# Gated cross-attention followed by a gated routed-and-shared-expert feed-forward with residuals

A Trainium2 kernel in raw Bass, and a series of changes to it. Each change is traced through the code, then its result is given.

The kernel runs in two phases on five engines that are ordered only by semaphores. `phase1` is a software pipeline over 32 batches: one step loads the batch after `bl`, projects `bl`, computes values for `bv`, row maxima for `bm`, scores and softmax for `be`, and the normalised output projection for `bf`, with SBUF operands rotating through three buffers. The eight PSUM banks are divided by use: row scores, score units, the value product, and three banks `D0`, `D1` and `D2` that several projections and transposes share in turn. `phase2` takes the 25 token tiles in seven groups through layer norm, routing, the up and down matmuls and accumulation into `y`, with two alternating buffers. Loads and stores go through the sync engine's queue, and the last attention step already issues the first two feed-forward slots.

## The inputs

The reference program's inputs, by name, type and shape:

~~~text
x: float32 [32, 100, 256]
ctx_1024: float32 [32, 361, 256]
g_xattn: float32 [1]
g_ffn: float32 [1]
L0_xattn_Wq: float32 [256, 256]
L0_xattn_bq: float32 [256]
L0_xattn_Wk: float32 [256, 256]
L0_xattn_bk: float32 [256]
L0_xattn_Wv: float32 [256, 256]
L0_xattn_bv: float32 [256]
L0_xattn_Wo: float32 [256, 256]
L0_xattn_bo: float32 [256]
L0_ffn_gate_weight: float32 [8, 256]
L0_ffn_gate_bias: float32 [8]
L0_ffn_up_weights: float32 [8, 128, 256]
L0_ffn_down_weights: float32 [8, 256, 128]
L0_ffn_shared_up_weight: float32 [512, 256]
L0_ffn_shared_down_weight: float32 [256, 512]
~~~

## The kernel

This version passes the check below. Parts that the changes do not touch are left out, as marked.

~~~python
from contextlib import ExitStack
import concourse.bass as bass
from concourse import mybir
F32 = mybir.dt.float32
BF16 = mybir.dt.bfloat16
F32R = mybir.dt.float32r
ALU = mybir.AluOpType
ACT = mybir.ActivationFunctionType
AX_X = mybir.AxisListType.X
B, SQ, SK, E = 32, 100, 361, 256
H, D = 16, 16
CI = E // 128
TOK = B * SQ
NE, HID, SHARED = 8, 128, 512
NJ = NE + SHARED // HID
EPS = 1e-5
SCALE = float(D) ** -0.5
ROUTED_SCALE = 2.5
K_PARTS = (0, 1, 2, 0, 1, 0)
Q_PARTS = (0, 0, 0, 1, 1, 2)
ROWS = 6 * D
MROWS = ROWS + 2
KT = 121
KSTEP = 120
NT = 3
HPU = 4
UNITS = H // HPU * NT
DV = 2 * D
GT = 4
TILES = TOK // 128
GROUPS = -(-TILES // GT)
SETS = NE + 1
LN_STATS, LN_NORM, LN_T = 3, 4, 5
ROUTER_OPS = 19
def unit(u):
    return u // NT, u % NT
def upto(per, b, extra=0):
    n = per * b + extra
    return min(n, per * B) if isinstance(n, int) else n
def wait(eng, sem, value):
    if not (isinstance(value, int) and value <= 0):
        eng.wait_ge(sem, value)
class At:
    def __init__(self, k, c):
        self.k, self.c = k, c
        self.buf = c % 3
        self.round = k + c // 3
        self.n = k * 3 + c
    def __add__(self, d):
        return At(self.k, self.c + d)
def build(nc, x, ctx_t, g_x, g_f, wq, bq, wk, bk, wv, bv, wo, bo, gate_t, gate_b, up_t, down_t, sup_t, sdown_t, out):
    kscr = nc.dram_tensor("kscr", [B, 3, E, SK], BF16, kind="Internal").ap()
    qscr = nc.dram_tensor("qscr", [B, 3, E, SQ], BF16, kind="Internal").ap()
    x2scr = nc.dram_tensor("x2scr", [TOK, E], F32, kind="Internal").ap()
    with ExitStack() as ctx:
        def sb(name, shape, dt=F32):
            return ctx.enter_context(nc.sbuf_tensor(name, shape, dt))
        def sem(name):
            return ctx.enter_context(nc.semaphore(name))
        psum = ctx.enter_context(nc.psum_tensor("psum", [128, 8, 512], F32))
        ident = sb("ident", [128, 128])
        wq_s, wk_s, wv_s, wo_s = (sb(n, [128, CI, E]) for n in ("wq_s", "wk_s", "wv_s", "wo_s"))
        bq_s, bk_s = sb("bq_s", [128, 2]), sb("bk_s", [128, 2])
        bv_s, bo_s, gbo = sb("bv_s", [SQ, E]), sb("bo_s", [SQ, E]), sb("gbo", [SQ, E])
        up_s = sb("up_s", [128, CI, NJ * HID])
# ... lines 66 to 84 left out
        mrow = sb("mrow", [H, 2, SQ], BF16)
        probs = sb("probs", [128, UNITS, HPU * SQ])
        pvt = sb("pvt", [128, HPU * SQ])
        rden = sb("rden", [SQ, H])
# ... lines 89 to 100 left out
        spare = probs[:].rearrange("p u n -> p (u n)")
        n_y, n_h = 2 * GT * E, GT * 128
        y = spare[:, 0:n_y].rearrange("p (a t e) -> p a t e", a=2, t=GT)
        relu = spare[:, n_y:n_y + 2 * n_h].rearrange("p (a n) -> p a n", a=2)
        spare_v = vs[:].rearrange("p b t h d -> p (b t h d)")
        sq = spare_v[:, 0:2 * n_h].rearrange("p (a n) -> p a n", a=2)
        with ExitStack() as early:
            def sb1(name, shape, dt=F32):
                return early.enter_context(nc.sbuf_tensor(name, shape, dt))
            kp = sb1("kp", [128, 3, 3, 2, SK], BF16)
            ctxt = sb1("ctxt", [128, 3, CI, SK])
            kf, kr = sb1("kf", [128, 2, SK]), sb1("kr", [128, 2, SK])
            ks_buf = {i: sb1(f"ks{i}", [128, H, SK], BF16) for i in (2, 0, 1)}
            ks = [ks_buf[i] for i in range(3)]
        up_hi, down_hi = sb("up_hi", [128, CI, NJ * HID], F32R), sb("down_hi", [128, NJ, E], F32R)
        up_lo, down_lo = sb("up_lo", [128, CI, NJ * HID], F32R), sb("down_lo", [128, NJ, E], F32R)
        sq_hi, sq_lo = sb("sq_hi", [128, 3, GT * 128], F32R), sb("sq_lo", [128, 3, GT * 128], F32R)
        cw = sb("cw", [128, 2, GT, NE])
        rt = sb("rt", [128, 12, GT, NE])
        big = sb("big", [128, 2, GT, NE, NE])
        consts = sem("consts")
        made = sem("made")
        fills = sem("fills")
        gates_ready = sem("gates_ready")
        gbo_ready = sem("gbo_ready")
        xl_in = [sem(f"xl_in{i}") for i in range(3)]
        stats_done, meanvar_ready, vareps_ready = sem("stats_done"), sem("meanvar_ready"), sem("vareps_ready")
        rstd_ready, xn_ready = sem("rstd_ready"), sem("xn_ready")
        xnt_mm, xnt_ready = sem("xnt_mm"), sem("xnt_ready")
        q_mm, q_ready, q_chain, qp_ready = sem("q_mm"), sem("q_ready"), sem("q_chain"), sem("qp_ready")
        qscr_out = [sem(f"qscr_out{i}") for i in range(3)]
        ctx_in = [sem(f"ctx_in{i}") for i in range(3)]
        xr_in = [sem(f"xr_in{i}") for i in range(3)]
        qs_in = [sem(f"qs_in{i}") for i in range(3)]
        ks_in = [sem(f"ks_in{i}") for i in range(3)]
        m_in = [sem(f"m_in{i}") for i in range(3)]
        kscr_out = [sem(f"kscr_out{i}") for i in range(3)]
        x2_out = [sem(f"x2_out{i}") for i in range(3)]
        k_mm, k_ready, kr_ready, k_chain, kp_ready = (
            sem("k_mm"), sem("k_ready"), sem("kr_ready"), sem("k_chain"), sem("kp_ready"))
        v_mm, v_ready = sem("v_mm"), sem("v_ready")
        row_mm, max_ready, mt_mm, mhi_ready, mrow_ready = (
# ... lines 143 to 156 left out
        norm_chain = sem("norm_chain")
        acc_ready = sem("acc_ready")
        y_out = [sem(f"y_out{i}") for i in range(2)]
        N_CONST = 18 * 16
        ROW_BANK, SCORE_BANK, PV_BANK, D0, D1, D2 = (0, 1), (2, 3), 4, 5, 6, 7
        LN_BANK, LOGIT_BANK, UP_BANK, DOWN_BANK = 0, 1, (2, 3), (4, 6)
        def phase1(eng, do, before={}):
            def edge(s):
                before.get(s, lambda: None)()
                do(*(At((s + d) // 3, (s + d) % 3) if 0 <= s + d < B else None for d in (3, 2, 1, 0, -1)))
            loops = (B - 4) // 3 + 1
            for s in range(-3, 3):
                edge(s)
            with eng.Fori(1, loops - 1) as k:
                for c in range(3):
                    do(*(At(k, c + d) for d in (3, 2, 1, 0, -1)))
            for s in range(3 * (loops - 1), B + 1):
                edge(s)
        def first_of(g):
            return (0, 2)[g] if isinstance(g, int) and g < 2 else g * GT - 3
        def tiles_of(g):
            return g + 2 if isinstance(g, int) and g < 2 else GT
        def phase2(eng, ffn):
            ffn((0, 0, 0), (1, 1, 0))
            ffn((1, 1, 0), (2, 0, 1))
            with eng.Fori(0, 2) as k:
                ffn((k * 2 + 2, 0, k + 1), (k * 2 + 3, 1, k + 1))
                ffn((k * 2 + 3, 1, k + 1), (k * 2 + 4, 0, k + 2))
            ffn((6, 0, 3), None)
        FIRST_SLOTS = {3: 0, 7: 1}
        def slots_left(g):
            return range(len(FIRST_SLOTS) if isinstance(g, int) and g == 0 else 0, NJ)
        block = ctx.enter_context(nc.Block())
        @block.sync
        def _(sp):
# ... lines 192 to 197 left out
            ):
                sp.dma_start(dst[:], src).then_inc(consts, 16)
            for half in range(2):
                sp.dma_start(bq_s[:, half:half + 1], bq.rearrange("(a p o) -> a p o", p=128, o=1)[half]).then_inc(consts, 16)
                sp.dma_start(bk_s[:, half:half + 1], bk.rearrange("(a p o) -> a p o", p=128, o=1)[half]).then_inc(consts, 16)
            for n, g in enumerate((g_x, g_f)):
                sp.dma_start(g_raw[:, n:n + 1], g.partition_broadcast(128)).then_inc(consts, 16)
# ... lines 205 to 208 left out
            def load_ahead(b):
                wait(sp, v_mm, NT * (b.n - 2))
                sp.dma_start(ctxt[:, b.buf], ctx_t[b.n].rearrange("(c p) n -> p c n", p=128)).then_inc(ctx_in[b.buf], 16)
                wait(sp, xn_ready, b.n - 2)
                sp.dma_start(xl[:, b.buf], x[bass.ds(b.n * SQ, SQ), :]).then_inc(xl_in[b.buf], 16)
            def step(bl, bv, bm, be, bf):
                if bl is not None and not (isinstance(bl.n, int) and bl.n + 1 >= B):
                    load_ahead(bl + 1)
                if bv is not None:
                    wait(sp, score_mm, UNITS * (bv.n - 2))
                    sp.wait_ge(kscr_out[bv.buf], (bv.round + 1) * 16)
                    kv = kscr[bv.n].rearrange("r (d h) k -> (r d) (h k)", h=H)
# ... lines 221 to 228 left out
                    sp.dma_start(xr[:, bm.buf], x[bass.ds(bm.n * SQ, SQ), :]).then_inc(xr_in[bm.buf], 16)
                if bl is not None:
                    sp.wait_ge(kp_ready, bl.n + 1)
                    sp.dma_start(kscr[bl.n].rearrange("r (a p) k -> p r a k", p=128), kp[:, bl.buf]).then_inc(kscr_out[bl.buf], 16)
                    sp.wait_ge(qp_ready, bl.n + 1)
                    sp.dma_start(qscr[bl.n].rearrange("r (a p) q -> p r a q", p=128), qp[:, bl.buf]).then_inc(qscr_out[bl.buf], 16)
                if bf is not None:
                    sp.wait_ge(x2_ready, bf.n + 1)
                    sp.dma_start(x2scr[bass.ds(bf.n * SQ, SQ), :], x2[:, bf.buf]).then_inc(x2_out[bf.buf], 16)
                if bm is not None:
                    sp.wait_ge(mrow_ready, bm.n + 1)
                    for r in range(2):
                        sp.dma_start(qs[ROWS + r:ROWS + r + 1, bm.buf], mrow[:, r, :]).then_inc(m_in[bm.buf], 16)
            x2_v = x2scr[first_of(2) * 128:TOK, :].rearrange("(g t p) e -> g p t e", t=GT, p=128)
            out_v = out[first_of(2) * 128:TOK, :].rearrange("(g t p) e -> g p t e", t=GT, p=128)
            def group_of(v, whole, g):
                if isinstance(g, int) and g < 2:
                    return whole[first_of(g) * 128:(first_of(g) + tiles_of(g)) * 128, :].rearrange("(t p) e -> p t e", p=128)
                return v[g - 2]
            def load_group(g, p, k):
                sp.dma_start(xin2[:, p, 0:tiles_of(g)], group_of(x2_v, x2scr, g)).then_inc(ln_in[p], 16)
            def load_first():
                for i in range(3):
                    sp.wait_ge(x2_out[i], 16 * len(range(i, -(-tiles_of(0) * 128 // SQ), 3)))
                load_group(0, 0, 0)
            def ffn(now, ahead):
                g, p, k = now
                if ahead:
                    load_group(*ahead)
                sp.wait_ge(acc_ready, (g + 1) * SETS)
                sp.dma_start(group_of(out_v, out, g), y[:, p, 0:tiles_of(g)]).then_inc(y_out[p], 16)
            load_ahead(At(0, 0))
            phase1(sp, step, {B - 3: load_first})
            for i in range(3):
                sp.wait_ge(x2_out[i], 16 * len(range(i, B, 3)))
            phase2(sp, ffn)
            for p in range(2):
                sp.wait_ge(y_out[p], 16 * len(range(p, GROUPS, 2)))
        @block.gpsimd
        def _(gp):
            nc.gpsimd.memset(ident[:], 0.0).then_inc(made, 1)
# ... lines 270 to 275 left out
            def make_rstd(mv, ve, rs, rows, n, inp, mid, outp, count):
                gp.wait_ge(inp, count)
                nc.gpsimd.tensor_tensor(ve, mv, eps_s[0:rows, 0:n], ALU.add).then_inc(mid, 1)
                gp.wait_ge(mid, count)
                nc.gpsimd.tensor_tensor(rs, ve, half_neg[0:rows, 0:n], ALU.pow).then_inc(outp, 1)
            gp.wait_ge(fills, 1)
            gp.wait_ge(gbo_ready, 1)
            def step(bl, bv, bm, be, bf):
                if bl is not None:
                    b = bl.buf
                    make_rstd(meanvar[:, b, 1:2], vareps[:, b:b + 1], rstd[:, b:b + 1], SQ, 1,
                              meanvar_ready, vareps_ready, rstd_ready, bl.n + 1)
                if bf is not None:
                    gp.wait_ge(att0_ready, bf.n + 1)
                    wait(gp, att_t_mm, bf.n)
                    nc.gpsimd.tensor_tensor(att[:], att0[:], bv_s[:], ALU.add).then_inc(att_ready, 1)
                if bl is not None:
                    gp.wait_ge(k_ready, 2 * bl.n + 2)
                    nc.gpsimd.tensor_tensor(kp[:, b, 1], kf[:], kp[:, b, 0], ALU.subtract).then_inc(k_chain, 1)
                    gp.wait_ge(kr_ready, bl.n + 1)
                    gp.wait_ge(k_chain, bl.n + 1)
                    nc.gpsimd.tensor_tensor(kp[:, b, 2], kr[:], kp[:, b, 1], ALU.subtract).then_inc(kp_ready, 1)
                    gp.wait_ge(q_ready, bl.n + 1)
                    nc.gpsimd.tensor_tensor(qp[:, b, 1], qf[:], qp[:, b, 0], ALU.subtract)
                    nc.gpsimd.tensor_tensor(qr[:], qf[:], qp[:, b, 0], ALU.subtract).then_inc(q_chain, 1)
                    gp.wait_ge(q_chain, bl.n + 1)
                    nc.gpsimd.tensor_tensor(qp[:, b, 2], qr[:], qp[:, b, 1], ALU.subtract).then_inc(qp_ready, 1)
                if be is not None:
                    gp.wait_ge(xr_in[be.buf], (be.round + 1) * 16)
                    wait(gp, x2_ready, be.n - 2)
                    wait(gp, x2_out[be.buf], be.round * 16)
                    nc.gpsimd.tensor_tensor(xb[:, be.buf], xr[:, be.buf], gbo[:], ALU.add).then_inc(xb_ready, 1)
            def ln(g, p, k, part):
                n = tiles_of(g)
                if part == "norm":
                    make_rstd(meanvar2[:, p, 0:n, 1], vareps2[:, p, 0:n], rstd2[:, p, 0:n], 128, n,
                              t_meanvar, t_vareps, t_rstd, g + 1)
                elif part in range(n):
                    at = slice(part * 128, (part + 1) * 128)
                    gp.wait_ge(t_xhi, first_of(g) + part + 1)
                    nc.gpsimd.tensor_tensor(xlo[:, p, :, at], xraw[:, :, at], xhi[:, p, :, at],
                                            ALU.subtract).then_inc(t_xlo, 1)
            def square_lo(g, p, k, j):
                n = tiles_of(g) * 128
                gp.wait_ge(hi_ready, g * NJ + j + 1)
                nc.gpsimd.tensor_tensor(sq_lo[:, j % 3, 0:n], sq[:, j % 2, 0:n], sq_hi[:, j % 3, 0:n],
                                        ALU.subtract).then_inc(lo_ready, 1)
            def ffn(now, ahead):
                for j in range(NJ):
                    if j + 2 < NJ:
                        square_lo(*now, j + 2)
                    elif ahead:
                        square_lo(*ahead, j + 2 - NJ)
                    if ahead and j == LN_STATS:
                        ln(*ahead, "norm")
                    if ahead and 0 <= j - LN_T < GT:
                        ln(*ahead, j - LN_T)
# ... lines 333 to 336 left out
            phase2(gp, ffn)
        @block.scalar
        def _(act):
            act.wait_ge(consts, N_CONST)
            nc.scalar.activation(g_tanh[:], g_raw[:], ACT.Tanh).then_inc(gates_ready, 1)
            act.wait_ge(fills, 3)
            def exp_unit(be, i):
                act.wait_ge(score_mm, UNITS * be.n + i + 1)
                wait(act, pv_mm, UNITS * (be.n - 1) + i + 1)
                nc.scalar.activation(probs[0:KT, i], psum[0:KT, SCORE_BANK[i % 2], 0:HPU * SQ], ACT.Exp,
                                     scale=SCALE).then_inc(exp_ready, 1)
            def split_first(full, part, bank, bias, done):
                nc.scalar.activation(full, bank, ACT.Identity, bias=bias)
                ins = nc.scalar.activation(part, bank, ACT.Identity, bias=bias)
                if done is not None:
                    ins.then_inc(done, 1)
            def step(bl, bv, bm, be, bf):
                for i in range(H):
                    if not (bl or bv or bm or be) and i in FIRST_SLOTS:
                        slot((0, 0, 0), (1, 1, 0), FIRST_SLOTS[i])
                    if bl is not None and i < 2:
                        act.wait_ge(k_mm, 2 * bl.n + i + 1)
                        wait(act, kp_ready, bl.n)
                        wait(act, kscr_out[bl.buf], bl.round * 16)
                        split_first(kf[:, i], kp[:, bl.buf, 0, i], psum[:, (D0, D1)[i], 0:SK], bk_s[:, i:i + 1], k_ready)
                    if be is not None and 2 <= i < 2 + UNITS:
                        exp_unit(be, i - 2)
                    if bl is not None and i == 4:
                        act.wait_ge(xnt_mm, bl.n + 1)
                        wait(act, q_mm, bl.n)
                        nc.scalar.activation(xnt[:], psum[:, D2, 0:CI * SQ].rearrange("p (c q) -> p c q", c=CI),
                                             ACT.Copy).then_inc(xnt_ready, 1)
                    if bf is not None and i == 6:
                        act.wait_ge(att_t_mm, bf.n + 1)
                        wait(act, o_mm, bf.n)
                        nc.scalar.activation(att_t[:], psum[:, D0, 0:CI * SQ].rearrange("p (c q) -> p c q", c=CI),
                                             ACT.Copy).then_inc(att_t_ready, 1)
                    if bl is not None and i == 7:
                        act.wait_ge(q_mm, bl.n + 1)
                        wait(act, qp_ready, bl.n)
                        wait(act, qscr_out[bl.buf], bl.round * 16)
                        for half in range(2):
                            split_first(qf[:, half], qp[:, bl.buf, 0, half], psum[:, D2, half * SQ:(half + 1) * SQ],
                                        bq_s[:, half:half + 1], q_ready if half else None)
                if be is not None:
                    act.wait_ge(pv_mm, UNITS * (be.n + 1))
                    wait(act, pvt_mm, be.n)
                    nc.scalar.activation(pvt[:], psum[:, PV_BANK, 0:HPU * SQ], ACT.Copy).then_inc(pvt_ready, 1)
                if bv is not None:
                    for t in range(NT):
                        act.wait_ge(v_mm, NT * bv.n + t + 1)
                        wait(act, pv_mm, UNITS * (bv.n - 2))
                        nc.scalar.activation(vs[0:KT, bv.buf, t, :, 0:D],
                                             psum[0:KT, (D2, D1, D2)[t], 0:E].rearrange("p (h d) -> p h d", h=H),
                                             ACT.Copy).then_inc(v_ready, 1)
            def split_up():
                for i in range(3):
                    act.wait_ge(kscr_out[i], 16 * len(range(i, B, 3)))
                act.wait_ge(kp_ready, B)
                nc.scalar.activation(up_hi[:], up_s[:], ACT.Copy).then_inc(weights_hi, 1)
            def split_down():
                act.wait_ge(v_mm, NT * B)
                act.wait_ge(kp_ready, B)
                nc.scalar.activation(down_hi[:], down_s[:], ACT.Copy).then_inc(weights_hi, 1)
# ... lines 401 to 417 left out
            def square_hi(g, p, k, j):
                n = tiles_of(g) * 128
                act.wait_ge(up_mm, g * NJ + j + 1)
                nc.scalar.activation(relu[:, j % 2, 0:n], psum[:, UP_BANK[j % 2], 0:n], ACT.Relu).then_inc(relu_ready, 1)
                act.wait_ge(relu_ready, g * NJ + j + 1)
                wait(act, lo_ready, g * NJ + j - 1)
                nc.scalar.activation(sq[:, j % 2, 0:n], relu[:, j % 2, 0:n], ACT.Square)
                wait(act, down_mm, g * NJ + j - 2)
                nc.scalar.activation(sq_hi[:, j % 3, 0:n], relu[:, j % 2, 0:n], ACT.Square).then_inc(hi_ready, 1)
            def slot(now, ahead, j):
                if j + 2 < NJ:
                    square_hi(*now, j + 2)
                elif ahead:
                    square_hi(*ahead, j + 2 - NJ)
                if ahead and 0 <= j - LN_T < GT:
                    ln(*ahead, j - LN_T)
                if ahead and j == LN_T + GT:
                    ln(*ahead, "route")
            def ffn(now, ahead):
                for j in slots_left(now[0]):
                    slot(now, ahead, j)
# ... lines 439 to 443 left out
        def _(dve):
# ... lines 445 to 454 left out
            def aggregate(last, source, rows, seen, count):
                dve.wait_ge(seen, count)
                nc.vector.tensor_copy(carrier[0:rows], last)
                for out_ap, in_ap in source:
                    ins = nc.vector.bn_aggr(out_ap, in_ap)
                return ins
            def step(bl, bv, bm, be, bf):
                for h in range(H):
                    if bm is not None:
                        dve.wait_ge(row_mm, H * bm.n + h + 1)
                        if h == 0:
                            wait(dve, mt_mm, bm.n)
                        nc.vector.tensor_reduce(negmax[:, h:h + 1], psum[0:SQ, ROW_BANK[h % 2], 0:SK],
                                                axis=AX_X, op=ALU.max, negate=True).then_inc(max_ready, 1)
                    if bl is not None and h == 0:
                        b = bl.buf
                        dve.wait_ge(xl_in[b], (bl.round + 1) * 16)
                        nc.vector.bn_stats(stats[:, b], xl[:, b]).then_inc(stats_done, 1)
                        aggregate(stats[:, b, 0:1], [(meanvar[:, b], stats[:, b])], SQ, stats_done,
                                  bl.n + 1).then_inc(meanvar_ready, 1)
                    if bl is not None and h == 2:
                        dve.wait_ge(rstd_ready, bl.n + 1)
                        wait(dve, xnt_mm, bl.n)
                        nc.vector.tensor_scalar(xn[:], xl[:, b], meanvar[:, b, 0:1], rstd[:, b:b + 1],
                                                ALU.subtract, ALU.mult).then_inc(xn_ready, 1)
                    if bf is not None and h == 3:
                        pv = psum[0:SQ, D2, :].rearrange("p (h r) -> p h r", r=DV)
                        dve.wait_ge(pvt_mm, bf.n + 1)
                        nc.vector.reciprocal(rden[:], pv[:, :, D]).then_inc(rden_ready, 1)
                        dve.wait_ge(rden_ready, bf.n + 1)
                        wait(dve, att_ready, bf.n)
                        nc.vector.tensor_tensor(att0[:].rearrange("p (h d) -> p h d", h=H), pv[:, :, 0:D],
                                                rden[:].unsqueeze(2).broadcast_to([SQ, H, D]), ALU.mult).then_inc(att0_ready, 1)
                    if bl is not None and h == 4:
                        dve.wait_ge(k_ready, 2 * bl.n + 2)
                        wait(dve, kp_ready, bl.n)
                        nc.vector.tensor_tensor(kr[:], kf[:], kp[:, b, 0], ALU.subtract).then_inc(kr_ready, 1)
                    if bf is not None and h == 10:
                        dve.wait_ge(o_mm, bf.n + 1)
                        dve.wait_ge(xb_ready, bf.n + 1)
                        nc.vector.scalar_tensor_tensor(out=x2[:, bf.buf], in0=psum[0:SQ, D1, 0:E], scalar=g_tanh[0:SQ, 0:1],
                                                       in1=xb[:, bf.buf], op0=ALU.mult, op1=ALU.add).then_inc(x2_ready, 1)
                if bm is not None:
                    dve.wait_ge(mt_mm, bm.n + 1)
                    prev = bm + -1
                    wait(dve, m_in[prev.buf], (prev.round + 1) * 32)
                    nc.vector.tensor_copy(mrow[:, 0], psum[0:H, D0, 0:SQ]).then_inc(mhi_ready, 1)
                    dve.wait_ge(mhi_ready, bm.n + 1)
                    nc.vector.tensor_tensor(mrow[:, 1], psum[0:H, D0, 0:SQ], mrow[:, 0], ALU.subtract).then_inc(mrow_ready, 1)
            def route(g, p):
                n = tiles_of(g)
                done = [g * ROUTER_OPS]
                def link(ins):
                    done[0] = done[0] + 1
                    ins.then_inc(router, 1)
                    dve.wait_ge(router, done[0])
                esig, den, score, sfc = (rt[:, i, 0:n] for i in (0, 1, 2, 3))
                hi, lo, m1, m2 = (rt[:, i, 0:n, 0:4] for i in (4, 5, 6, 7))
# ... lines 513 to 546 left out
            def ln(g, p, k, part):
# ... lines 548 to 562 left out
                w, den = route(g, p)
                nc.vector.tensor_scalar(rt[:, 4, 0:n, 0:1], den[:, :, 0:1], 1e-20, None, ALU.add).then_inc(norm_chain, 1)
                dve.wait_ge(norm_chain, 3 * g + 1)
                nc.vector.reciprocal(rt[:, 5, 0:n, 0:1], rt[:, 4, 0:n, 0:1]).then_inc(norm_chain, 1)
                dve.wait_ge(norm_chain, 3 * g + 2)
                nc.vector.tensor_scalar(rt[:, 6, 0:n, 0:1], rt[:, 5, 0:n, 0:1], g_tanh[:, 1:2], None,
                                        ALU.mult).then_inc(norm_chain, 1)
                dve.wait_ge(norm_chain, 3 * g + 3)
                wait(dve, acc_ready, SETS * (g - 1))
                nc.vector.scalar_tensor_tensor(out=cw[:, p, 0:n], in0=w, scalar=ROUTED_SCALE,
                                               in1=rt[:, 6, 0:n, 0:1].broadcast_to([128, n, NE]),
                                               op0=ALU.mult, op1=ALU.mult).then_inc(cw_ready, 1)
            def weights_lo():
                dve.wait_ge(weights_hi, 2)
                dve.wait_ge(score_mm, UNITS * (B - 1))
                nc.vector.tensor_tensor(up_lo[:], up_s[:], up_hi[:], ALU.subtract).then_inc(lo_weights, 1)
                nc.vector.tensor_tensor(down_lo[:], down_s[:], down_hi[:], ALU.subtract).then_inc(lo_weights, 1)
            def accumulate(g, p, k, i):
                n = tiles_of(g)
                dve.wait_ge(down_mm, g * NJ + SHARED // HID + i)
                if i == 0:
                    wait(dve, y_out[p], k * 16)
                else:
                    wait(dve, acc_ready, g * SETS + i)
                bank = DOWN_BANK[(p + i) % 2]
                if i == 0:
                    for t in range(0, n, 2):
                        m = min(2, n - t)
                        ins = nc.vector.scalar_tensor_tensor(
                            out=y[:, p, t:t + m].rearrange("p t e -> p (t e)"), in0=psum[:, bank + t // 2, 0:m * E],
                            scalar=g_tanh[:, 1:2], in1=xin2[:, p, t:t + m].rearrange("p t e -> p (t e)"),
                            op0=ALU.mult, op1=ALU.add)
                else:
                    if i == 1:
                        dve.wait_ge(cw_ready, g + 1)
                    for t in range(n):
                        ins = nc.vector.scalar_tensor_tensor(
                            out=y[:, p, t], in0=psum[:, bank + t // 2, (t % 2) * E:(t % 2 + 1) * E],
                            scalar=cw[:, p, t, i - 1:i], in1=y[:, p, t], op0=ALU.mult, op1=ALU.add)
                ins.then_inc(acc_ready, 1)
            def ffn(now, ahead):
                for j in range(NJ):
                    if j == 0:
                        ln(*now, "route")
                    if j >= SHARED // HID:
                        accumulate(*now, j - SHARED // HID)
                    if ahead and j == LN_STATS:
                        ln(*ahead, "norm")
                    if ahead and j == LN_NORM:
                        ln(*ahead, "normalise")
                accumulate(*now, SETS - 1)
            phase1(dve, step, {B - 2: lambda: (ln(0, 0, 0, "norm"), ln(0, 0, 0, "normalise")), B - 1: weights_lo})
            phase2(dve, ffn)
        @block.tensor
        def _(pe):
# ... lines 618 to 621 left out
            def row_scores(b, h):
                wait(pe, max_ready, H * b.n + h - 1)
                if h == 0:
                    pe.wait_ge(qs_in[b.buf], (b.round + 1) * (6 * 16))
                    pe.wait_ge(ks_in[b.buf], (b.round + 1) * (3 * 16))
                mm(psum[0:SQ, ROW_BANK[h % 2], 0:SK], qs[0:ROWS, b.buf, h], ks[b.buf][0:ROWS, h],
                   start=True, stop=True).then_inc(row_mm, 1)
            def static(*values):
                return all(isinstance(v, int) for v in values)
            def k_proj(b, half):
                if half == 0:
                    pe.wait_ge(ctx_in[b.buf], (b.round + 1) * 16)
                    wait(pe, mrow_ready, upto(1, b.n - 2))
                    if static(b.n) and b.n <= 2:
                        wait(pe, k_ready, 2 * b.n - 1)
                else:
                    wait(pe, v_ready, upto(NT, b.n - 2, 2))
                    if static(b.n) and b.n <= 1:
                        wait(pe, k_ready, 2 * b.n)
                for c in range(CI):
                    ins = mm(psum[:, (D0, D1)[half], 0:SK], wk_s[:, c, half * 128:(half + 1) * 128], ctxt[:, b.buf, c],
                             start=(c == 0), stop=(c == CI - 1))
                ins.then_inc(k_mm, 1)
            def x_transpose(b):
                pe.wait_ge(xn_ready, b.n + 1)
                wait(pe, att0_ready, b.n - 3)
                if static(b.n) and b.n <= 3:
                    wait(pe, v_ready, NT * (b.n - 1))
                    wait(pe, q_ready, b.n)
                for c in range(CI):
                    ins = nc.tensor.transpose(psum[:, D2, c * SQ:(c + 1) * SQ], xn[:, c * 128:(c + 1) * 128], ident[0:SQ, 0:SQ])
                ins.then_inc(xnt_mm, 1)
            def q_proj(b):
                pe.wait_ge(xnt_ready, b.n + 1)
                for half in range(2):
                    for c in range(CI):
                        ins = mm(psum[:, D2, half * SQ:(half + 1) * SQ], wq_s[:, c, half * 128:(half + 1) * 128],
                                 xnt[:, c], start=(c == 0), stop=(c == CI - 1))
                ins.then_inc(q_mm, 1)
            def v_proj(b, t):
# ... lines 662 to 665 left out
                elif t == 1:
                    wait(pe, x2_ready, b.n - 2)
                    if static(b.n) and b.n <= 2:
                        pe.wait_ge(k_ready, 2 * b.n + 4)
                else:
                    pe.wait_ge(v_ready, NT * b.n + 1)
                for c in range(CI):
                    ins = mm(psum[0:KT, (D2, D1, D2)[t], 0:E], ctxt[:, b.buf, c, t * KSTEP:t * KSTEP + KT], wv_s[:, c],
                             start=(c == 0), stop=(c == CI - 1))
                ins.then_inc(v_mm, 1)
            def scores(b, u):
                wait(pe, exp_ready, UNITS * b.n + u - 1)
                if u == 0:
                    pe.wait_ge(m_in[b.buf], (b.round + 1) * 32)
                c, t = unit(u)
                for j in range(HPU):
                    h = c * HPU + j
                    ins = mm(psum[0:KT, SCORE_BANK[u % 2], j * SQ:(j + 1) * SQ], ks[b.buf][0:MROWS, h, t * KSTEP:t * KSTEP + KT],
                             qs[0:MROWS, b.buf, h], start=True, stop=True)
                ins.then_inc(score_mm, 1)
            def times_v(b, u):
                pe.wait_ge(exp_ready, UNITS * b.n + u + 1)
                if u == 0:
                    pe.wait_ge(v_ready, NT * (b.n + 1))
                    wait(pe, pvt_ready, b.n)
                c, t = unit(u)
                n = KT if t == NT - 1 else KSTEP
                for j in range(HPU):
                    ins = mm(psum[j * DV:(j + 1) * DV, PV_BANK, c * SQ:(c + 1) * SQ], vs[0:n, b.buf, t, c * HPU + j],
                             probs[0:n, u, j * SQ:(j + 1) * SQ], start=(t == 0), stop=(t == NT - 1))
                ins.then_inc(pv_mm, 1)
            def pv_transpose(b):
                pe.wait_ge(pvt_ready, b.n + 1)
                wait(pe, v_ready, upto(NT, b.n + 3))
                if static(b.n) and b.n + 2 >= B:
                    pe.wait_ge(att0_ready, b.n)
                for c in range(H // HPU):
                    ins = nc.tensor.transpose(psum[0:SQ, D2, c * 128:(c + 1) * 128], pvt[:, c * SQ:(c + 1) * SQ], ident[:])
                ins.then_inc(pvt_mm, 1)
            def att_transpose(b):
                pe.wait_ge(att_ready, b.n + 1)
                wait(pe, k_ready, upto(2, b.n + 4, 1))
                if static(b.n) and b.n + 4 >= B:
                    pe.wait_ge(mrow_ready, upto(1, b.n + 2))
                for c in range(CI):
                    ins = nc.tensor.transpose(psum[:, D0, c * SQ:(c + 1) * SQ], att[:, c * 128:(c + 1) * 128], ident[0:SQ, 0:SQ])
                ins.then_inc(att_t_mm, 1)
            def out_proj(b):
                pe.wait_ge(att_t_ready, b.n + 1)
                wait(pe, k_ready, upto(2, b.n + 4, 2))
                if static(b.n) and b.n + 4 >= B:
                    pe.wait_ge(v_ready, upto(NT, b.n + 2, 2))
                for c in range(CI):
                    ins = mm(psum[0:SQ, D1, 0:E], att_t[:, c], wo_s[:, c], start=(c == 0), stop=(c == CI - 1))
                ins.then_inc(o_mm, 1)
            def max_transpose(b):
                pe.wait_ge(max_ready, H * (b.n + 1))
                wait(pe, att_t_ready, b.n - 1)
                if static(b.n) and (b.n <= 1 or b.n + 2 >= B):
                    pe.wait_ge(k_ready, upto(2, b.n + 2, 1))
                nc.tensor.transpose(psum[0:H, D0, 0:SQ], negmax[:], ident[0:SQ, 0:SQ]).then_inc(mt_mm, 1)
            def step(bl, bv, bm, be, bf):
                for i in range(H):
                    if not (bl or bv or bm or be) and i in FIRST_SLOTS:
                        slot((0, 0, 0), (1, 1, 0), FIRST_SLOTS[i])
                    if bm is not None:
                        row_scores(bm, i)
                    if bl is not None and i < 2:
                        k_proj(bl, i)
                    if bf is not None and i == 2:
                        pv_transpose(bf)
                    if be is not None and 2 <= i < 2 + UNITS:
                        scores(be, i - 2)
                    if bl is not None and i == 4:
                        x_transpose(bl)
                    if bf is not None and i == 6:
                        att_transpose(bf)
                    if bl is not None and i == 7:
                        q_proj(bl)
                    if bf is not None and i == 9:
                        out_proj(bf)
                    if be is not None and 4 <= i < 4 + UNITS:
                        times_v(be, i - 4)
                if bv is not None:
                    v_proj(bv, 0)
                if bm is not None:
                    max_transpose(bm)
                if bv is not None:
                    v_proj(bv, 1)
                    v_proj(bv, 2)
            def ln(g, p, k, part):
                n = tiles_of(g)
                if part in range(n):
                    t = part
                    pe.wait_ge(t_xn, first_of(g) + t + 1)
                    wait(pe, t_xhi, first_of(g) + t)
                    for c in range(CI):
                        ins = nc.tensor.transpose(psum[:, LN_BANK, c * 128:(c + 1) * 128],
                                                  xn2[:, t, c * 128:(c + 1) * 128], ident[:])
                    ins.then_inc(t_xnt_mm, 1)
# ... lines 766 to 774 left out
            def up(g, p, k, j):
                if j == 0:
                    pe.wait_ge(t_xlo, first_of(g) + tiles_of(g))
                wait(pe, relu_ready, g * NJ + j - 1)
                n = tiles_of(g) * 128
                at = slice(j * HID, (j + 1) * HID)
                parts = [(w[:, c, at], v[:, p, c, 0:n]) for c in range(CI)
                         for w, v in ((up_hi, xhi), (up_hi, xlo), (up_lo, xhi))]
                for i, (w, v) in enumerate(parts):
                    ins = mm(psum[:, UP_BANK[j % 2], 0:n], w, v, start=(i == 0), stop=(i == len(parts) - 1))
                ins.then_inc(up_mm, 1)
            def down(g, p, k, j):
# ... lines 787 to 789 left out
                if first:
                    wait(pe, acc_ready, g * SETS + i - 1)
                for t in range(tiles_of(g)):
                    at = slice(t * 128, (t + 1) * 128)
# ... lines 794 to 799 left out
            def slot(now, ahead, j):
                if j + 2 < NJ:
                    up(*now, j + 2)
                elif ahead:
                    up(*ahead, j + 2 - NJ)
                down(*now, j)
                if ahead and 0 <= j - LN_T < GT:
                    ln(*ahead, j - LN_T)
                if ahead and j == LN_T + GT:
                    ln(*ahead, "route")
            def ffn(now, ahead):
                if isinstance(now[0], int) and now[0] == 0:
                    pe.wait_ge(x2_ready, B)
                    pe.wait_ge(att0_ready, B)
                    pe.wait_ge(mrow_ready, B)
                for j in slots_left(now[0]):
                    slot(now, ahead, j)
            def transposes_first():
                pe.wait_ge(max_ready, H * B)
                for t in range(tiles_of(0)):
                    ln(0, 0, 0, t)
            def ups_first():
                ln(0, 0, 0, "route")
                pe.wait_ge(exp_ready, UNITS * B)
                pe.wait_ge(lo_weights, 2)
                for j in range(2):
                    up(0, 0, 0, j)
            phase1(pe, step, {B - 1: transposes_first, B: ups_first})
            phase2(pe, ffn)
_ORDER = ("x", "ctx_t", "g_x", "g_f", "wq", "bq", "wk", "bk", "wv", "bv", "wo", "bo",
          "gate_t", "gate_b", "up_t", "down_t", "sup_t", "sdown_t")
def kernel(**inputs):
# ... lines 832 to 835 left out
    def by_dim(w):
        return w.reshape(w.shape[:-1] + (H, D)).swapaxes(-1, -2).reshape(w.shape)
# ... lines 838 to 851 left out
    for name in _ORDER:
        a = np.ascontiguousarray(laid[name])
        arrays[f"in_{name}"] = a
        args.append(nc.dram_tensor(f"in_{name}", a.shape, mybir.dt.from_np(a.dtype), kind="ExternalInput").ap())
    args.append(nc.dram_tensor("out_0", (TOK, E), F32, kind="ExternalOutput").ap())
# ... lines 857 to 860 left out
~~~

## The check

Each version is built for the chip and then run in the instruction-level simulator with its race detector on. The run must end, and the outputs must be finite and agree with the reference within bounds. A version can fail by a data race (a PSUM bank conflict among them), a semaphore race, a deadlock, NaN or inf, wrong values, a read of memory that it has not written, or a refusal by the build. The simulator fills memory that was never written with NaN and refuses most reads of bytes that still belong to an earlier tile.

## Change 1, to the kernel above

~~~diff
--- before.py
+++ after.py
@@ -31,6 +31,7 @@
 GROUPS = -(-TILES // GT)
 SETS = NE + 1
 LN_STATS, LN_NORM, LN_T = 3, 4, 5
+K_AT, X_AT, Q_AT, ATT_AT, OUT_AT, KR_AT = (0, 4), 6, 9, 7, 11, 6
 ROUTER_OPS = 19
 def unit(u):
     return u // NT, u % NT
@@ -354,24 +355,26 @@
                 for i in range(H):
                     if not (bl or bv or bm or be) and i in FIRST_SLOTS:
                         slot((0, 0, 0), (1, 1, 0), FIRST_SLOTS[i])
-                    if bl is not None and i < 2:
-                        act.wait_ge(k_mm, 2 * bl.n + i + 1)
+                    if be is not None and 2 <= i < 2 + UNITS:
+                        exp_unit(be, i - 2)
+                    if bl is not None and i in K_AT:
+                        half = K_AT.index(i)
+                        act.wait_ge(k_mm, 2 * bl.n + half + 1)
                         wait(act, kp_ready, bl.n)
                         wait(act, kscr_out[bl.buf], bl.round * 16)
-                        split_first(kf[:, i], kp[:, bl.buf, 0, i], psum[:, (D0, D1)[i], 0:SK], bk_s[:, i:i + 1], k_ready)
-                    if be is not None and 2 <= i < 2 + UNITS:
-                        exp_unit(be, i - 2)
-                    if bl is not None and i == 4:
+                        split_first(kf[:, half], kp[:, bl.buf, 0, half], psum[:, (D0, D1)[half], 0:SK],
+                                    bk_s[:, half:half + 1], k_ready)
+                    if bl is not None and i == X_AT:
                         act.wait_ge(xnt_mm, bl.n + 1)
                         wait(act, q_mm, bl.n)
                         nc.scalar.activation(xnt[:], psum[:, D2, 0:CI * SQ].rearrange("p (c q) -> p c q", c=CI),
                                              ACT.Copy).then_inc(xnt_ready, 1)
-                    if bf is not None and i == 6:
+                    if bf is not None and i == ATT_AT:
                         act.wait_ge(att_t_mm, bf.n + 1)
                         wait(act, o_mm, bf.n)
                         nc.scalar.activation(att_t[:], psum[:, D0, 0:CI * SQ].rearrange("p (c q) -> p c q", c=CI),
                                              ACT.Copy).then_inc(att_t_ready, 1)
-                    if bl is not None and i == 7:
+                    if bl is not None and i == Q_AT:
                         act.wait_ge(q_mm, bl.n + 1)
                         wait(act, qp_ready, bl.n)
                         wait(act, qscr_out[bl.buf], bl.round * 16)
@@ -485,11 +488,11 @@
                         wait(dve, att_ready, bf.n)
                         nc.vector.tensor_tensor(att0[:].rearrange("p (h d) -> p h d", h=H), pv[:, :, 0:D],
                                                 rden[:].unsqueeze(2).broadcast_to([SQ, H, D]), ALU.mult).then_inc(att0_ready, 1)
-                    if bl is not None and h == 4:
+                    if bl is not None and h == KR_AT:
                         dve.wait_ge(k_ready, 2 * bl.n + 2)
                         wait(dve, kp_ready, bl.n)
                         nc.vector.tensor_tensor(kr[:], kf[:], kp[:, b, 0], ALU.subtract).then_inc(kr_ready, 1)
-                    if bf is not None and h == 10:
+                    if bf is not None and h == OUT_AT + 1:
                         dve.wait_ge(o_mm, bf.n + 1)
                         dve.wait_ge(xb_ready, bf.n + 1)
                         nc.vector.scalar_tensor_tensor(out=x2[:, bf.buf], in0=psum[0:SQ, D1, 0:E], scalar=g_tanh[0:SQ, 0:1],
@@ -730,19 +733,19 @@
                         slot((0, 0, 0), (1, 1, 0), FIRST_SLOTS[i])
                     if bm is not None:
                         row_scores(bm, i)
-                    if bl is not None and i < 2:
-                        k_proj(bl, i)
                     if bf is not None and i == 2:
                         pv_transpose(bf)
                     if be is not None and 2 <= i < 2 + UNITS:
                         scores(be, i - 2)
-                    if bl is not None and i == 4:
+                    if bl is not None and i in K_AT:
+                        k_proj(bl, K_AT.index(i))
+                    if bl is not None and i == X_AT:
                         x_transpose(bl)
-                    if bf is not None and i == 6:
+                    if bf is not None and i == ATT_AT:
                         att_transpose(bf)
-                    if bl is not None and i == 7:
+                    if bl is not None and i == Q_AT:
                         q_proj(bl)
-                    if bf is not None and i == 9:
+                    if bf is not None and i == OUT_AT:
                         out_proj(bf)
                     if be is not None and 4 <= i < 4 + UNITS:
                         times_v(be, i - 4)
~~~

The change moves the second half of the K projection, the Q and output projections, two of the transposes and their consumers to new head slots named by constants such as `K_AT` and `OUT_AT`. Two things are to be checked: whether each new user of banks `D0`, `D1` and `D2` starts only after the previous contents are read, and whether the reordered waits in the engines' `step` functions, last step's `slot` calls included, form no cycle.

On `D0` the tensor engine still issues `k_proj` half 0, `att_transpose`, `max_transpose`; on `D1` `k_proj` half 1, `out_proj`, `v_proj` 1; on `D2` `pv_transpose`, `x_transpose`, `q_proj`, `v_proj` 0 and 2. Each user's counted wait is untouched: `att_transpose` needs `k_ready` at 2·`bl.n` + 1, `out_proj` needs 2·`bl.n` + 2, and `x_transpose` needs `att0_ready` at `bl.n - 3`, which includes `bf`. Every bank's old reader is still awaited.

In a step, `k_proj` and its copy share slots 0 and 4, and the subtraction into `kr` comes at 6. `x_transpose` and its copy meet at 6, `att_transpose` and its copy at 7, `q_proj` and its copy at 9. `out_proj` at 11 precedes its consumer at 12. Past slot 0, `row_scores` at slot i waits only for the reductions up to i - 2.

In the last step the second `slot` call now precedes `att_transpose` and the `att_t` copy on both engines. That copy feeds only `out_proj` there, which already followed the call, and of this step's tensor work `att_ready` needs only `pv_transpose` at slot 2. No circle forms.

Verdict: it passes the check.

Result: the version passed the check.

## Change 2, to the kernel above

~~~diff
--- before.py
+++ after.py
@@ -246,6 +246,7 @@
                     return whole[first_of(g) * 128:(first_of(g) + tiles_of(g)) * 128, :].rearrange("(t p) e -> p t e", p=128)
                 return v[g - 2]
             def load_group(g, p, k):
+                wait(sp, y_out[p], k * 16)
                 sp.dma_start(xin2[:, p, 0:tiles_of(g)], group_of(x2_v, x2scr, g)).then_inc(ln_in[p], 16)
             def load_first():
                 for i in range(3):
~~~

The change makes `load_group` wait for `y_out[p]` to reach `k * 16` before it issues the load into `xin2[:, p]`. Two things are to be checked: whether the stores that raise `y_out[p]` to that value are issued earlier on the same queue, and whether the load's `ln_in[p]` increment can still arrive without any engine waiting in a circle.

Groups obey g = 2k + p in every tuple of `phase2`. From group 1 on, the load for g is issued in the `ffn` whose `now` is g - 1, before that group's own store. By then the sync engine has issued the stores of groups 0 to g - 2, among them p, p + 2, up to g - 2: exactly k stores on `y_out[p]`, each worth 16. For g = 4 the wait is 32, from groups 0 and 2; for g = 6 it is 48, from 0, 2 and 4. For groups 0 and 1 the value is the int 0 and `wait` emits nothing.

The store of g - 2 needed `acc_ready` at (g - 1)·9. The vector engine reaches that with `accumulate(*now, SETS - 1)` at the end of `ffn` for g - 2, before its `ffn` for g - 1 asks for anything of group g. The sync engine already passed that same `acc_ready` wait before the load. The new wait therefore depends only on DMAs already in flight; once they finish, the load goes out and raises `ln_in[p]`. No engine waits in a circle.

Verdict: it passes the check.

Result: the version passed the check.

## Change 3, on top of change 1

~~~diff
--- before.py
+++ after.py
@@ -488,7 +488,7 @@
                         wait(dve, att_ready, bf.n)
                         nc.vector.tensor_tensor(att0[:].rearrange("p (h d) -> p h d", h=H), pv[:, :, 0:D],
                                                 rden[:].unsqueeze(2).broadcast_to([SQ, H, D]), ALU.mult).then_inc(att0_ready, 1)
-                    if bl is not None and h == KR_AT:
+                    if bl is not None and h == 4:
                         dve.wait_ge(k_ready, 2 * bl.n + 2)
                         wait(dve, kp_ready, bl.n)
                         nc.vector.tensor_tensor(kr[:], kf[:], kp[:, b, 0], ALU.subtract).then_inc(kr_ready, 1)
~~~

The change moves the vector engine's subtraction into `kr` from slot `KR_AT` back to slot 4, where the second half of the K projection is also issued. Two things are to be checked: whether `k_ready` can reach `2 * bl.n + 2` while the vector engine is held at that slot, and whether `kf` and `kp[:, b, 0]` are complete when the subtraction reads them.

At h = 4 the vector engine first issues the reduction for that head, which needs `row_mm` at 16·`bm.n` + 5. The tensor engine raises that with `row_scores` at slot 4, ahead of `k_proj` for half 1 in the same slot. To get there, `row_scores(bm, 4)` needs only `max_ready` at 16·`bm.n` + 3, the reductions for h = 0 to 2. `scores(be, 2)` needs the exponential of scalar slot 2, and `k_proj` half 1 needs `v_ready` of the step before. The scalar engine's slot 4 takes `exp_unit(be, 2)` and then the second half, raising `k_ready` to 2·`bl.n` + 2. While the vector engine is held, the tensor engine first needs later vector work at `row_scores(bm, 7)`, past slot 4. No circle closes.

`split_first` writes `kf` first, then `kp`, and attaches `k_ready` to the second activation; ScalarE's queue is strict FIFO. The value 2·`bl.n` + 2 counts both halves, so both operands are complete. `wait(dve, kp_ready, bl.n)` still protects `kr` until GPSIMD has consumed the previous batch's contents.

Verdict: it passes the check.

Result: the version passed the check.
